# A change to a kernel

A Trainium2 kernel in Tile for eight cores. Each change is traced through the code before it is run; then its result is given, and at the end why.

## The inputs

From the reference program:

~~~python
kernel_name = 'mk_flamingo_gated_d1_seqx_r8_4635b0'
~~~

The reference program's inputs, by name, type and shape, before any split over the cores:

~~~text
x: bfloat16 [4, 256, 128]
ctx_1024: bfloat16 [4, 256, 128]
g_xattn: bfloat16 [1]
g_ffn: bfloat16 [1]
L0_xattn_igate_w: bfloat16 [8, 384]
L0_xattn_igate_b: bfloat16 [8]
L0_xattn_fgate_w: bfloat16 [8, 384]
L0_xattn_fgate_b: bfloat16 [8]
L0_xattn_ln_scale: bfloat16 [128]
L0_ffn_switch_w: bfloat16 [128, 8]
L0_ffn_switch_b: bfloat16 [8]
L0_ffn_w1: bfloat16 [8, 128, 512]
L0_ffn_b1: bfloat16 [8, 512]
L0_ffn_w2: bfloat16 [8, 512, 128]
L0_ffn_b2: bfloat16 [8, 128]
~~~

## The kernel

This version passes the check below.

~~~python
import numpy as np
import ml_dtypes
from concourse import bass, mybir
AF = mybir.ActivationFunctionType
ALU = mybir.AluOpType
AX = mybir.AxisListType
ET = mybir.EngineType
BF = mybir.dt.bfloat16
FH = mybir.dt.float16
F32 = mybir.dt.float32
P = 128
NH = 8
DH = 16
NEG = -1e30
OFF = -float(2.0 ** 99)
QS = 16.0
GRP = [list(range(8))]
def input_shard_spec():
    return {
        "x": (("core_a", "core_b"), None, None),
        "ctx_1024": (("core_a", "core_b"), None, None),
    }
def _const_a():
    i = np.arange(P)
    cols = [
        np.where(i[:, None] <= i[None, :], 0.0, NEG),
        np.repeat((i[:, None] // DH == np.arange(NH)[None, :]) * (0.25 / QS), DH + 1, axis=1),
        ((i[:, None] // DH) % 4 == np.arange(4)[None, :]) * (0.25 / QS),
        np.repeat(np.arange(8)[None, :], P, 0),
    ]
    return np.concatenate(cols, axis=1).astype(ml_dtypes.bfloat16)
def kernel(tc, ins, outs):
    nc = tc.nc
    out = outs[0]
    blob_a = nc.inline_tensor(_const_a(), name="blob_a")
    V, S, G, T = nc.vector, nc.scalar, nc.gpsimd, nc.tensor
    order = tc.manual_schedule(engines={ET.PE, ET.DVE, ET.Activation, ET.Pool, ET.SP})
    with tc.sbuf_pool(name="sb", bufs=1) as sb, tc.psum_pool(name="pa", bufs=1) as pa, order:
        def t(shape, dt, name):
            return sb.tile(shape, dt, name=name)
        X2 = t([P, 2, P], BF, "X2")
        C2 = t([P, 2, P], BF, "C2")
        Xo = t([P, P], BF, "Xo")
        Co = t([P, P], BF, "Co")
        FBr = t([P, 1], F32, "FBr")
        CA = t([P, blob_a.shape[1]], BF, "CA")
        W = t([16, 3, P], BF, "W")
        w1 = t([P, 8, 512], BF, "w1")
        w2 = t([P, 8, 4, P], BF, "w2")
        LNS = t([P, P], BF, "LNS")
        GG = t([P, 2], BF, "GG")
        sw = t([P, 8], BF, "sw")
        gbp = t([P, 16], BF, "gbp")
        swp = t([P, 8], BF, "swp")
        b1 = t([P, 512], BF, "b1")
        b2 = t([P, 8, P], BF, "b2")
        Ib = t([P, P], BF, "Ib")
        Ih = t([P, P], FH, "Ih")
        Iq = t([P, P], FH, "Iq")
        If = t([P, P], F32, "If")
        Uf = t([P, P], F32, "Uf")
        Lf = t([P, P], F32, "Lf")
        zb = t([P, 512], BF, "zb")
        zf = t([P, P], F32, "zf")
        onf = t([P, P], F32, "onf")
        nof = t([P, P], F32, "nof")
        on = t([P, P], BF, "on")
        FBt = t([P, 2], F32, "FBt")
        gP = t([P, 8], F32, "gP")
        pI = t([40, 8], BF, "pI")
        nI = t([40, 8], BF, "nI")
        pH = t([40, P], BF, "pH")
        nH = t([40, P], BF, "nH")
        MT = CA[:, 0:128]
        BD = CA[:, 128:264]
        HM = CA[:, 264:268]
        iota = CA[:, 268:276]
        Ahl = t([40, P], BF, "Ahl")
        Mb = t([40, P], BF, "Mb")
        AEb = t([40, 1], BF, "AEb")
        dA = t([40, 8], BF, "dA")
        vO = t([P, 8, DH + 1], FH, "vO")
        vP1 = t([P, 8, DH + 1], BF, "vP1")
        vP = t([P, 8, DH + 1], FH, "vP")
        chalf = t([P, 2], F32, "chalf")
        S.preload_act_table(AF.Softplus)
        nc.sync.dma_start(out=X2[:], in_=ins["x"][0].rearrange("(j p) d -> p j d", p=P))
        G.dma_start(out=W[0:8], in_=ins["L0_xattn_igate_w"].rearrange("h (a d) -> h a d", a=3))
        nc.sync.dma_start(out=C2[:], in_=ins["ctx_1024"][0].rearrange("(j p) d -> p j d", p=P))
        nc.sync.dma_start(out=W[8:16], in_=ins["L0_xattn_fgate_w"].rearrange("h (a d) -> h a d", a=3))
        V.memset(zb[:], 0.0)
        V.memset(gbp[:], 0.0)
        V.memset(zf[:], 0.0)
        V.memset(onf[:], 1.0)
        V.memset(nof[:], -1.0)
        V.memset(on[:], 1.0)
        V.memset(chalf[:], -0.5)
        V.memset(b1[:], 0.0)
        V.memzero(b2[:])
        V.memset(FBt[:, 0:1], OFF)
        V.memset(FBt[:, 1:2], 0.0)
        rV = V.snap(V.partition_id() % 2)
        G.affine_select(out=Ib[:], in_=zb[:, 0:P], pattern=[[-1, P]], compare_op=ALU.not_equal, fill=1.0,
                        base=0, channel_multiplier=1)
        nc.sync.dma_start(out=gbp[0:1, 0:8], in_=ins["L0_xattn_igate_b"][:].unsqueeze(0))
        nc.sync.dma_start(out=gbp[0:1, 8:16], in_=ins["L0_xattn_fgate_b"][:].unsqueeze(0))
        nc.sync.dma_start(out=CA[:], in_=blob_a[:, :])
        G.affine_select(out=If[:], in_=zf[:], pattern=[[-1, P]], compare_op=ALU.not_equal, fill=1.0,
                        base=0, channel_multiplier=1)
        G.affine_select(out=Lf[:], in_=nof[:], pattern=[[-1, P]], compare_op=ALU.is_gt, fill=0.0,
                        base=0, channel_multiplier=1)
        G.affine_select(out=Uf[:], in_=onf[:], pattern=[[1, P]], compare_op=ALU.is_ge, fill=0.0,
                        base=0, channel_multiplier=-1)
        nc.sync.dma_start(out=GG[:, 0:1], in_=ins["g_xattn"][:].unsqueeze(0).to_broadcast([P, 1]))
        nc.sync.dma_start(out=GG[:, 1:2], in_=ins["g_ffn"][:].unsqueeze(0).to_broadcast([P, 1]))
        nc.sync.dma_start(out=LNS[:], in_=ins["L0_xattn_ln_scale"][:].unsqueeze(0).to_broadcast([P, P]))
        V.tensor_scalar(Iq[:], Ib[:], QS, None, op0=ALU.mult)
        V.tensor_copy(out=FBr[:], in_=FBt[:, bass.ds(rV, 1)])
        V.memset(swp[:], 0.0)
        V.memset(Mb[:], 0.0)
        V.memset(Ahl[:], 0.0)
        V.memset(pI[:], 0.0)
        V.memset(AEb[:], 0.0)
        V.memset(dA[:], 0.0)
        V.memset(vO[:, :, DH:DH + 1], 1.0)
        V.memset(vP1[:, :, DH:DH + 1], 1.0)
        nc.sync.dma_start(out=w1[:], in_=ins["L0_ffn_w1"].rearrange("e d f -> d e f"))
        nc.sync.dma_start(out=b2[0:1], in_=ins["L0_ffn_b2"][:].unsqueeze(0))
        nc.sync.dma_start(out=b1[0:8], in_=ins["L0_ffn_b1"][:, :])
        nc.sync.dma_start(out=sw[:], in_=ins["L0_ffn_switch_w"][:, :])
        nc.sync.dma_start(out=swp[0:1], in_=ins["L0_ffn_switch_b"][:].unsqueeze(0))
        nc.sync.dma_start(out=w2[:], in_=ins["L0_ffn_w2"].rearrange("e (p c) d -> p e c d", c=4))
        trash = pa.tile([P, 512], F32, name="trash", tag="b7")
        def fill(n, w=512):
            for _ in range(n):
                T.matmul(trash[:, 0:w], zb[:, 0:P], zb[:, 0:w], start=True, stop=True)
        fill(4)
        st = t([P, 2, 6], F32, "st")
        mv = t([P, 2, 2], F32, "mv")
        rs = t([P, 2], F32, "rs")
        trx = pa.tile([P, 2, P], BF, name="trx", tag="b0")
        trc = pa.tile([P, 2, P], BF, name="trc", tag="b1")
        xT = t([P, 2, P], BF, "xT")
        cT = t([P, 2, P], BF, "cT")
        nm = t([16, 1], F32, "nm")
        junk = t([16, P], F32, "junk")
        Wc = t([16, P], BF, "Wc")
        wt = pa.tile([P, 2, 16], F32, name="wt", tag="b2")
        wT = t([P, 2, 16], BF, "wT")
        gq = pa.tile([P, 2, 16], F32, name="gq", tag="b3")
        gc = pa.tile([P, 2, 16], F32, name="gc", tag="b4")
        gcs = t([P, 2, 16], F32, "gcs")
        g = t([P, 2, 16], F32, "g")
        ve = t([P, 2], F32, "ve")
        Xs = [X2[:, 0], Xo[:]]
        Cs = [C2[:, 0], Co[:]]
        V.tensor_copy(out=Xo[:].unsqueeze(1), in_=X2[:, bass.ds(rV, 1), :])
        for j in range(2):
            T.transpose(trx[:, j], Xs[j], Ib[:])
        fill(1, 256)
        for j in range(2):
            V.bn_stats(st[:, j], Xs[j])
        V.tensor_copy(out=Co[:].unsqueeze(1), in_=C2[:, bass.ds(rV, 1), :])
        for j in range(2):
            V.bn_aggr(mv[:, j], st[:, j])
        V.tensor_scalar(ve[:], mv[:, :, 1], 1e-5, None, op0=ALU.add)
        G.tensor_tensor(rs[:], ve[:], chalf[:], op=ALU.pow)
        V.tensor_copy(out=xT[:], in_=trx[:])
        S.activation(junk[:], W[:, 0], AF.Identity, scale=-1.0 / P, accum_out=nm[:])
        for j in range(2):
            T.transpose(trc[:, j], Cs[j], Ib[:])
        V.tensor_copy(out=cT[:], in_=trc[:])
        T.matmul(wt[:, 1], W[:, 1], Ib[0:16, 0:16], start=True, stop=False)
        T.matmul(wt[:, 1], W[:, 2], Ib[0:16, 0:16], start=False, stop=True)
        T.matmul(wt[:, 0], W[:, 0], Ib[0:16, 0:16], start=True, stop=False)
        T.matmul(wt[:, 0], nm[:].to_broadcast([16, P]), If[0:16, 0:16], start=False, stop=True)
        S.copy(wT[:], wt[:])
        fill(1, 128)
        for j in range(2):
            T.matmul(gc[:, j], on[:], gbp[:], start=True, stop=False)
            T.matmul(gc[:, j], cT[:, j], wT[:, 1], start=False, stop=True)
        for j in range(2):
            T.matmul(gq[:, j], xT[:, j], wT[:, 0], start=True, stop=True)
        V.tensor_copy(out=gcs[:], in_=gc[:])
        for j in range(2):
            V.scalar_tensor_tensor(g[:, j], gq[:, j], rs[:, j:j + 1], gcs[:, j], op0=ALU.mult, op1=ALU.add)
        sp = t([P, 2, 8], F32, "sp")
        S.activation(sp[:], g[:, :, 8:16], AF.Softplus, scale=-1.0)
        S.preload_act_table_set("natural_log_exp_and_others")
        V.tensor_scalar(gP[:], g[:, 0, 0:8], FBr[:], None, op0=ALU.add)
        xn = t([P, P], FH, "xn")
        V.tensor_scalar(xn[:], Xo[:], mv[:, 1, 0:1], rs[:, 1:2], op0=ALU.subtract, op1=ALU.mult)
        V.tensor_copy(out=pI[0:8], in_=Ib[0:8, 0:8])
        V.tensor_copy(out=pI[32:40], in_=Ib[32:40, 32:40])
        V.tensor_scalar(nI[:], Ib[0:40, 0:8], -1.0, None, op0=ALU.mult)
        V.tensor_copy(out=pH[:].rearrange("p (h d) -> p h d", h=8), in_=pI[:].unsqueeze(2).to_broadcast([40, 8, DH]))
        V.tensor_copy(out=Ih[:], in_=Ib[:])
        V.tensor_scalar(nH[:], pH[:], -1.0, None, op0=ALU.mult)
        kM = t([P, 4, P], FH, "kM")
        G.tensor_tensor(kM[:], cT[:, 1].unsqueeze(1).to_broadcast([P, 4, P]),
                        HM.unsqueeze(2).to_broadcast([P, 4, P]), op=ALU.mult)
        G.tensor_copy(out=vO[:, :, 0:DH], in_=Co[:].rearrange("p (h d) -> p h d", h=8))
        G.tensor_copy(out=vP1[:, :, 0:DH], in_=C2[:, 0].rearrange("p (h d) -> p h d", h=8))
        aP = pa.tile([8, P], F32, name="aP", tag="b2")
        aO = pa.tile([8, P], F32, name="aO", tag="b1")
        lds = [pa.tile([P, 4, P], F32, name=f"ld{hh}", tag=f"b{5 + hh}") for hh in range(2)]
        for hh in range(2):
            T.matmul(lds[hh][:], Ib[:], MT.unsqueeze(1).to_broadcast([P, 4, P]), start=True, stop=False)
        fill(1, 256)
        T.matmul(aO[:], g[:, 1, 0:8], If[:], start=True, stop=False)
        T.matmul(aP[:], gP[:], If[:], start=True, stop=False)
        trq = pa.tile([P, P], F32, name="trq", tag="b0")
        T.matmul(trq[:], xn[:], Iq[:], start=True, stop=True)
        T.matmul(aP[:], sp[:, 0], Lf[:], start=False, stop=True)
        T.matmul(aO[:], sp[:, 1], Uf[:], start=False, stop=True)
        qT = t([P, P], FH, "qT")
        AP_ = t([8, 1], F32, "AP_")
        V.tensor_copy(out=qT[:], in_=trq[:])
        V.reduce_max(out=AP_[:], in_=aP[:], axis=AX.X)
        V.tensor_tensor_scan(Mb[0:8], zf[0:8], aO[:], AP_[:], op0=ALU.add, op1=ALU.max)
        G.tensor_scalar(dA[0:8], nI[0:8], AP_[:], 0.0, op0=ALU.mult, op1=ALU.add)
        G.tensor_copy(out=AEb[0:8], in_=AP_[:])
        V.tensor_copy(out=Ahl[0:8], in_=aO[:])
        V.tensor_tensor(Ahl[32:40], aO[:], Ahl[0:8], op=ALU.subtract)
        qkp = [pa.tile([P, 4, P], F32, name=f"qk{hh}", tag=f"b{3 + hh}") for hh in range(2)]
        eP = pa.tile([P, 8], F32, name="eP", tag="b0")
        wz = pa.tile([P, P + 8], F32, name="wz", tag="b2")
        for m in range(4):
            for hh in range(2):
                ps = slice(64 * hh, 64 * hh + 64)
                T.matmul(qkp[hh][:, m], kM[ps, m], qT[ps, :], start=True, stop=True)
        T.matmul(eP[:], Lf[:], sp[:, 0], start=True, stop=False)
        T.matmul(eP[:], If[:], gP[:], start=False, stop=False)
        T.matmul(wz[:, P:P + 8], Uf[:], sp[:, 1], start=True, stop=False)
        T.matmul(eP[:], on[0:40, :], dA[:], start=False, stop=True)
        for hh in range(2):
            for h in range(4):
                k = hh * 4 + h
                T.matmul(lds[hh][:, h], nI[:, k:k + 1].to_broadcast([40, P]), Mb[:], start=False, stop=False)
        T.matmul(wz[:, 0:P], nH[:], Mb[:], start=False, stop=False)
        T.matmul(wz[:, 0:P], pH[:], AEb[:].to_broadcast([40, P]), start=False, stop=False)
        T.matmul(wz[:, P:P + 8], Mb[:], nI[:], start=False, stop=True)
        for hh in range(2):
            T.matmul(lds[hh][:].rearrange("p h d -> p (h d)"), Ahl[:],
                     pI[:, hh * 4:hh * 4 + 4].unsqueeze(2).to_broadcast([40, 4, P]), start=False, stop=True)
        e2 = t([P, 2], F32, "e2")
        e3 = t([P, 2], F32, "e3")
        e4 = t([P, 2], F32, "e4")
        S.activation(e2[:], GG[:], AF.Exp, scale=2.0)
        G.tensor_scalar(e3[:], e2[:], 1.0, 0.0, op0=ALU.add, op1=ALU.add)
        ew = t([P, 8], F32, "ew")
        ez = t([P, P + 8], F32, "ez")
        Eb = t([P, 8, P], FH, "Eb")
        Cb = t([P, 8, P], FH, "Cb")
        qks = t([P, 8, P], FH, "qks")
        S.copy(qks[:, 0:4], qkp[0][:])
        S.activation(ew[:], eP[:], AF.Exp)
        S.activation(ez[:], wz[:], AF.Exp)
        for q in range(4):
            S.activation(Eb[:, 2 * q:2 * q + 2], lds[q // 2][:, (q % 2) * 2:(q % 2) * 2 + 2], AF.Exp)
        V.tensor_copy(out=qks[:, 4:8], in_=qkp[1][:])
        V.reciprocal(e4[:], e3[:])
        num = pa.tile([P, 8, DH + 1], F32, name="num", tag="b1")
        stp = pa.tile([P, 136], F32, name="stp", tag="b0")
        stb = t([P, 136], FH, "stb")
        qTw = t([P, P], FH, "qTw")
        em = t([P, 8], F32, "em")
        G.tensor_tensor(vP[:], vP1[:], ew[:].unsqueeze(2).to_broadcast([P, 8, DH + 1]), op=ALU.mult)
        G.tensor_scalar(em[:], ez[:, P:P + 8], 1e-6, 0.0, op0=ALU.add, op1=ALU.add)
        T.matmul(stp[:], C2[:, 0], vP[:].rearrange("p h d -> p (h d)"), start=True, stop=True)
        V.tensor_tensor(qTw[:], qT[:], ez[:, 0:P], op=ALU.mult)
        V.tensor_tensor(stb[:], stp[:], BD, op=ALU.mult)
        T.matmul(num[:].rearrange("p h d -> p (h d)"), qTw[:], stb[:], start=True, stop=False)
        for q in range(4):
            hs = slice(2 * q, 2 * q + 2)
            V.tensor_tensor(Cb[:, hs], Eb[:, hs], qks[:, hs], op=ALU.mult)
            for h in range(2 * q, 2 * q + 2):
                T.matmul(num[:, h], Cb[:, h], vO[:, h], start=False, stop=(h == 7))
        th = t([P, 2], F32, "th")
        gs = t([P, P], F32, "gs")
        dx = t([P, 8], F32, "dx")
        dn = t([P, 8], F32, "dn")
        rn = t([P, 8], F32, "rn")
        hb = t([P, 8, DH], F32, "hb")
        hf = hb[:].rearrange("p h d -> p (h d)")
        den = num[:, :, DH]
        G.tensor_scalar(th[:], e4[:], -2.0, 1.0, op0=ALU.mult, op1=ALU.add)
        G.tensor_scalar(gs[:], LNS[:], th[:, 0:1], 0.0, op0=ALU.mult, op1=ALU.add)
        V.scalar_tensor_tensor(dx[:], den, 1e-6, em[:], op0=ALU.add, op1=ALU.max)
        V.scalar_tensor_tensor(dn[:], den, 1e-6, dx[:], op0=ALU.subtract, op1=ALU.max, reverse0=True)
        V.reciprocal(rn[:], dn[:])
        V.tensor_tensor(hb[:], num[:, :, 0:DH], rn[:].unsqueeze(2).to_broadcast([P, 8, DH]), op=ALU.mult)
        def stats(src, n):
            s6 = t([P, 6], F32, f"s6{n}")
            m2 = t([P, 2], F32, f"m2{n}")
            lv = t([P, 1], F32, f"lv{n}")
            rr = t([P, 1], F32, f"rr{n}")
            V.bn_stats(s6[:], src)
            V.bn_aggr(m2[:], s6[:])
            S.activation(lv[:], m2[:, 1:2], AF.Ln, bias=1e-5)
            S.activation(rr[:], lv[:], AF.Exp, scale=-0.5)
            return m2, rr
        m2, rr = stats(hf, "h")
        hg = t([P, P], F32, "hg")
        x2 = t([P, P], F32, "x2")
        V.scalar_tensor_tensor(hg[:], hf, m2[:, 0:1], gs[:], op0=ALU.subtract, op1=ALU.mult)
        V.scalar_tensor_tensor(x2[:], hg[:], rr[:], Xo[:], op0=ALU.mult, op1=ALU.add)
        m3, r3 = stats(x2[:], "x")
        S.preload_act_table(AF.Gelu_apprx_tanh)
        tf = t([P, P], FH, "tf")
        V.tensor_scalar(tf[:], x2[:], m3[:, 0:1], r3[:], op0=ALU.subtract, op1=ALU.mult)
        trash2 = pa.tile([P, 512], F32, name="trash2", tag="b1")
        def fill2(n, w=512):
            for _ in range(n):
                T.matmul(trash2[:, 0:w], zb[:, 0:P], zb[:, 0:w], start=True, stop=True)
        hps = {}
        def bias1(e):
            hps[e] = pa.tile([P, 4, P], F32, name=f"hp{e}", tag=f"b{(3, 4, 5, 6, 7, 0)[e % 6]}")
            for c in range(4):
                T.matmul(hps[e][:, c], b1[:, c::4], Ib[:, e:e + 1].to_broadcast([P, P]), start=(c == 0),
                         stop=False)
        for e in range(6):
            bias1(e)
        fill2(5)
        trt = pa.tile([P, P], FH, name="trt", tag="b2")
        T.transpose(trt[:], tf[:], Ih[:])
        tT = t([P, P], FH, "tT")
        V.tensor_copy(out=tT[:], in_=trt[:])
        lg = pa.tile([P, 8], F32, name="lg", tag="b2")
        mx8 = t([P, 8], F32, "mx8")
        ix8 = t([P, 8], mybir.dt.uint32, "ix8")
        ixf = t([P, 1], F32, "ixf")
        oh = t([P, 8], F32, "oh")
        dl = t([P, 8], F32, "dl")
        el = t([P, 8], F32, "el")
        se = t([P, 1], F32, "se")
        s1 = t([P, 1], F32, "s1")
        tnh = t([P, 8], F32, "tnh")
        dm = t([P, 8], F32, "dm")
        rd = t([P, 8], F32, "rd")
        cf = t([P, 8], F32, "cf")
        lgs = t([P, 8], F32, "lgs")
        ob = t([P, P], BF, "ob")
        ges = {}
        def w1_bank(e):
            for c in range(4):
                T.matmul(hps[e][:, c], w1[:, e, c::4], tT[:], start=False, stop=(c == 3))
            ge = sb.tile([P, 4, P], BF, name=f"ge{e}", tag="ge", bufs=6)
            ges[e] = ge
            S.activation(ge[:], hps[e][:], AF.Gelu_apprx_tanh)
        def w2_bank(e):
            y = pa.tile([P, P], F32, name=f"y{e}", tag=f"b{(1, 2, 5, 6, 7, 0, 1, 2)[e]}")
            ys[e] = y
            T.matmul(y[:], on[:], b2[:, e], start=True, stop=False)
            for c in range(4):
                T.matmul(y[:], ges[e][:, c], w2[:, e, c], start=False, stop=(c == 3))
        state = {}
        def pick(e):
            a = ob if e == 7 else t([P, P], F32, f"acc{e}")
            V.scalar_tensor_tensor(a[:], ys[e][:], cf[:, e:e + 1], state["acc"][:], op0=ALU.mult, op1=ALU.add)
            state["acc"] = a
        ys = {}
        state["acc"] = x2
        w1_bank(0)
        T.matmul(lg[:], tT[:], sw[:], start=True, stop=False)
        T.matmul(lg[:], on[:], swp[:], start=False, stop=True)
        w1_bank(1)
        w1_bank(2)
        V.tensor_copy(out=lgs[:], in_=lg[:])
        V.max(out=mx8[:], in_=lgs[:])
        V.tensor_scalar(dl[:], lgs[:], mx8[:, 0:1], 0.5, op0=ALU.subtract, op1=ALU.mult)
        V.max_index(out=ix8[:], in_max=mx8[:], in_values=lgs[:])
        S.activation(tnh[:], dl[:], AF.Tanh)
        V.tensor_copy(out=ixf[:], in_=ix8[:, 0:1])
        V.tensor_scalar(oh[:], iota, ixf[:], th[:, 1:2], op0=ALU.is_equal, op1=ALU.mult)
        V.tensor_scalar(dm[:], tnh[:], -1.0, 1.0, op0=ALU.mult, op1=ALU.add)
        V.reciprocal(rd[:], dm[:])
        V.scalar_tensor_tensor(el[:], tnh[:], 1.0, rd[:], op0=ALU.add, op1=ALU.mult)
        V.reduce_sum(out=se[:], in_=el[:], axis=AX.X)
        V.reciprocal(s1[:], se[:])
        V.tensor_scalar(cf[:], oh[:], s1[:], None, op0=ALU.mult)
        w1_bank(3)
        w2_bank(0)
        w1_bank(4)
        bias1(6)
        w2_bank(1)
        w1_bank(5)
        bias1(7)
        w2_bank(2)
        w1_bank(6)
        w2_bank(3)
        w1_bank(7)
        for e in range(8):
            if e > 3:
                w2_bank(e)
            pick(e)
        every = t([P, 8, P], BF, "every")
        with tc.collective(replica_groups=GRP, shared_outs=[every[:]], sems=1) as cc:
            (recv,) = cc.sems
            cc.remote_dma_broadcast_einops(every[:], ob[:], remote_sem=recv, repeat="R p f -> S p R f")
            cc.wait_inc(recv, 16, acquire=[every[:]])
        nc.sync.dma_start(out=out[:, :, :].rearrange("b (h p) d -> p (b h) d", p=P), in_=every[:])
~~~

## The check

Each version is built for the chip and then run in the instruction-level simulator with its race detector on. The run must end, and the outputs must be finite and agree with the reference within bounds. A version can fail by a data race, a semaphore race, a deadlock, NaN or inf, wrong values, a read of memory that it has not written, or a refusal by the build. The simulator fills memory that was never written with NaN and refuses most reads of bytes that still belong to an earlier tile. Tile gives a tile its slot at its first write; tiles of one tag take their slots in the order in which the code first writes them, while other ready work may be reordered; a deadlock over slots is found when the kernel is built.

## Change 1, to the kernel above

~~~diff
--- before.py
+++ after.py
@@ -99,7 +99,6 @@
         V.memzero(b2[:])
         V.memset(FBt[:, 0:1], OFF)
         V.memset(FBt[:, 1:2], 0.0)
-        rV = V.snap(V.partition_id() % 2)
         G.affine_select(out=Ib[:], in_=zb[:, 0:P], pattern=[[-1, P]], compare_op=ALU.not_equal, fill=1.0,
                         base=0, channel_multiplier=1)
         nc.sync.dma_start(out=gbp[0:1, 0:8], in_=ins["L0_xattn_igate_b"][:].unsqueeze(0))
@@ -111,11 +110,11 @@
                         base=0, channel_multiplier=1)
         G.affine_select(out=Uf[:], in_=onf[:], pattern=[[1, P]], compare_op=ALU.is_ge, fill=0.0,
                         base=0, channel_multiplier=-1)
+        rG = G.snap(G.partition_id() % 2)
+        G.tensor_copy(out=FBr[:], in_=FBt[:, bass.ds(rG, 1)])
         nc.sync.dma_start(out=GG[:, 0:1], in_=ins["g_xattn"][:].unsqueeze(0).to_broadcast([P, 1]))
         nc.sync.dma_start(out=GG[:, 1:2], in_=ins["g_ffn"][:].unsqueeze(0).to_broadcast([P, 1]))
         nc.sync.dma_start(out=LNS[:], in_=ins["L0_xattn_ln_scale"][:].unsqueeze(0).to_broadcast([P, P]))
-        V.tensor_scalar(Iq[:], Ib[:], QS, None, op0=ALU.mult)
-        V.tensor_copy(out=FBr[:], in_=FBt[:, bass.ds(rV, 1)])
         V.memset(swp[:], 0.0)
         V.memset(Mb[:], 0.0)
         V.memset(Ahl[:], 0.0)
@@ -142,46 +141,46 @@
         trc = pa.tile([P, 2, P], BF, name="trc", tag="b1")
         xT = t([P, 2, P], BF, "xT")
         cT = t([P, 2, P], BF, "cT")
-        nm = t([16, 1], F32, "nm")
+        nm = t([16, 1], BF, "nm")
         junk = t([16, P], F32, "junk")
-        Wc = t([16, P], BF, "Wc")
         wt = pa.tile([P, 2, 16], F32, name="wt", tag="b2")
         wT = t([P, 2, 16], BF, "wT")
         gq = pa.tile([P, 2, 16], F32, name="gq", tag="b3")
         gc = pa.tile([P, 2, 16], F32, name="gc", tag="b4")
-        gcs = t([P, 2, 16], F32, "gcs")
         g = t([P, 2, 16], F32, "g")
         ve = t([P, 2], F32, "ve")
         Xs = [X2[:, 0], Xo[:]]
         Cs = [C2[:, 0], Co[:]]
-        V.tensor_copy(out=Xo[:].unsqueeze(1), in_=X2[:, bass.ds(rV, 1), :])
-        for j in range(2):
-            T.transpose(trx[:, j], Xs[j], Ib[:])
+        G.tensor_copy(out=Xo[:].unsqueeze(1), in_=X2[:, bass.ds(rG, 1), :])
+        G.tensor_copy(out=Co[:].unsqueeze(1), in_=C2[:, bass.ds(rG, 1), :])
+        T.transpose(trx[:, 0], Xs[0], Ib[:])
         fill(1, 256)
+        T.transpose(trx[:, 1], Xs[1], Ib[:])
+        T.transpose(trc[:, 0], Cs[0], Ib[:])
+        T.matmul(wt[:, 1], W[:, 1], Ib[0:16, 0:16], start=True, stop=False)
+        T.matmul(wt[:, 1], W[:, 2], Ib[0:16, 0:16], start=False, stop=True)
+        T.matmul(wt[:, 0], W[:, 0], Ib[0:16, 0:16], start=True, stop=False)
+        T.matmul(wt[:, 0], nm[:].to_broadcast([16, P]), Ib[0:16, 0:16], start=False, stop=True)
+        T.transpose(trc[:, 1], Cs[1], Ib[:])
+        fill(1, 384)
         for j in range(2):
             V.bn_stats(st[:, j], Xs[j])
-        V.tensor_copy(out=Co[:].unsqueeze(1), in_=C2[:, bass.ds(rV, 1), :])
-        for j in range(2):
             V.bn_aggr(mv[:, j], st[:, j])
         V.tensor_scalar(ve[:], mv[:, :, 1], 1e-5, None, op0=ALU.add)
         G.tensor_tensor(rs[:], ve[:], chalf[:], op=ALU.pow)
-        V.tensor_copy(out=xT[:], in_=trx[:])
-        S.activation(junk[:], W[:, 0], AF.Identity, scale=-1.0 / P, accum_out=nm[:])
-        for j in range(2):
-            T.transpose(trc[:, j], Cs[j], Ib[:])
+        with nc.allow_low_precision("the row mean only feeds a bf16 weight"):
+            S.activation(junk[:], W[:, 0], AF.Identity, scale=-1.0 / P, accum_out=nm[:])
+        S.copy(xT[:], trx[:])
+        S.copy(wT[:], wt[:])
         V.tensor_copy(out=cT[:], in_=trc[:])
-        T.matmul(wt[:, 1], W[:, 1], Ib[0:16, 0:16], start=True, stop=False)
-        T.matmul(wt[:, 1], W[:, 2], Ib[0:16, 0:16], start=False, stop=True)
-        T.matmul(wt[:, 0], W[:, 0], Ib[0:16, 0:16], start=True, stop=False)
-        T.matmul(wt[:, 0], nm[:].to_broadcast([16, P]), If[0:16, 0:16], start=False, stop=True)
-        S.copy(wT[:], wt[:])
-        fill(1, 128)
         for j in range(2):
             T.matmul(gc[:, j], on[:], gbp[:], start=True, stop=False)
             T.matmul(gc[:, j], cT[:, j], wT[:, 1], start=False, stop=True)
         for j in range(2):
             T.matmul(gq[:, j], xT[:, j], wT[:, 0], start=True, stop=True)
-        V.tensor_copy(out=gcs[:], in_=gc[:])
+        V.tensor_scalar(Iq[:], Ib[:], QS, None, op0=ALU.mult)
+        gcs = t([P, 2, 16], F32, "gcs")
+        S.copy(gcs[:], gc[:])
         for j in range(2):
             V.scalar_tensor_tensor(g[:, j], gq[:, j], rs[:, j:j + 1], gcs[:, j], op0=ALU.mult, op1=ALU.add)
         sp = t([P, 2, 8], F32, "sp")
@@ -357,20 +356,27 @@
         state = {}
         def pick(e):
             a = ob if e == 7 else t([P, P], F32, f"acc{e}")
-            V.scalar_tensor_tensor(a[:], ys[e][:], cf[:, e:e + 1], state["acc"][:], op0=ALU.mult, op1=ALU.add)
-            state["acc"] = a
+            if e == 1:
+                V.tensor_scalar(a[:], ys[e][:], cf[:, e:e + 1], None, op0=ALU.mult)
+            else:
+                V.scalar_tensor_tensor(a[:], ys[e][:], cf[:, e:e + 1], state[e % 2][:], op0=ALU.mult, op1=ALU.add)
+            state[e % 2] = a
+            if e == 6:
+                a = t([P, P], F32, "accs")
+                V.tensor_tensor(a[:], state[0][:], state[1][:], op=ALU.add)
+                state[1] = a
         ys = {}
-        state["acc"] = x2
+        state[0] = x2
         w1_bank(0)
         T.matmul(lg[:], tT[:], sw[:], start=True, stop=False)
         T.matmul(lg[:], on[:], swp[:], start=False, stop=True)
         w1_bank(1)
-        w1_bank(2)
         V.tensor_copy(out=lgs[:], in_=lg[:])
         V.max(out=mx8[:], in_=lgs[:])
         V.tensor_scalar(dl[:], lgs[:], mx8[:, 0:1], 0.5, op0=ALU.subtract, op1=ALU.mult)
         V.max_index(out=ix8[:], in_max=mx8[:], in_values=lgs[:])
         S.activation(tnh[:], dl[:], AF.Tanh)
+        w1_bank(2)
         V.tensor_copy(out=ixf[:], in_=ix8[:, 0:1])
         V.tensor_scalar(oh[:], iota, ixf[:], th[:, 1:2], op0=ALU.is_equal, op1=ALU.mult)
         V.tensor_scalar(dm[:], tnh[:], -1.0, 1.0, op0=ALU.mult, op1=ALU.add)
~~~

### Trace

1. The diff, hunk by hunk.
- Hunk 1 drops `rV` on the vector engine.
- Hunk 2 adds `rG` on GpSimd, moves the `FBr` copy there, and removes the early `Iq` write.
- Hunk 3 makes `nm` bf16, drops the unused `Wc`, and moves the `Xo` and `Co` copies to GpSimd. It reorders the transposes into `trx` (b0) and `trc` (b1) and the matmuls into `wt` (b2), and changes a fill to width 384. It moves `xT` and `gcs` to the scalar engine, moves the `Iq` write later, and puts the `nm` activation after the `wt` matmuls.
- Hunk 4 splits the accumulation into `state[0]` and `state[1]`, and moves `w1_bank(2)` below the `tnh` activation.

2. Register move. `G.tensor_copy(out=FBr[:], in_=FBt[:, bass.ds(rG, 1)])` reads `FBt`. Both its columns are written earlier by `V.memset(FBt[:, 0:1], OFF)` and `V.memset(FBt[:, 1:2], 0.0)`. With rG in {0, 1} the slice stays inside two columns. Does any `rV` survive? The four uses (its definition, `FBr`, `Xo`, `Co`) are all removed or rewritten. `FBr` is first read by `V.tensor_scalar(gP[:], ...)`, far later. Closed.

3. `Xo` and `Co` on GpSimd. `X2` and `C2` are SBUF tiles, bf16 to bf16, loaded by DMAs earlier in the code, so GpSimd may read them. `T.transpose(trx[:, 1], Xs[1], Ib[:])` follows the `Xo` copy in the code, and `T.transpose(trc[:, 1], Cs[1], Ib[:])` follows the `Co` copy. `V.bn_stats(st[:, 1], Xs[1])` also comes after its producer. GpSimd later runs `pow` on `ve`, which needs `bn_aggr`, which needs `Xo`, already copied earlier on the same queue. No cycle there.

4. The `Iq` move. Its new write, `V.tensor_scalar(Iq[:], Ib[:], QS, ...)`, stands after the `gq` matmuls. Its only reader is `T.matmul(trq[:], xn[:], Iq[:], ...)`, well below. Closed by code order.

5. Who writes `nm` before the tensor engine reads it? The changed code, in order:
`T.matmul(wt[:, 0], W[:, 0], Ib[0:16, 0:16], start=True, stop=False)`
`T.matmul(wt[:, 0], nm[:].to_broadcast([16, P]), Ib[0:16, 0:16], start=False, stop=True)`
then `T.transpose(trc[:, 1], ...)`, `fill(1, 384)`, the `bn_stats` loop, `ve`, `rs`, and only then
`S.activation(junk[:], W[:, 0], AF.Identity, scale=-1.0 / P, accum_out=nm[:])`.
In the earlier version the activation preceded the matmul. `nm` is `t([16, 1], BF, "nm")`, from a pool with bufs=1 and its own name. Could an earlier line fill it? The memsets cover `zb`, `gbp`, `zf`, `onf`, `nof`, `on`, `chalf`, `b1`, `b2`, `FBt`, `swp`, `Mb`, `Ahl`, `pI`, `AEb`, `dA` and the ones columns of `vO` and `vP1`. None covers `nm`, and no DMA targets it. The activation is its only writer.

6. Could the dependency tracker turn this into matmul-after-activation anyway? Dependencies come from the access history as the code is traced. At the matmul, the history of `nm` holds no write, so there is nothing to wait for. The later activation then sees a prior read and must wait for the matmul, a write-after-read edge. The recorded order is therefore read first, write second, and no schedule respecting it gives the matmul the row mean. The first write, which would give the tile its slot, has not happened either.

7. What the read yields: 16 partitions of one bf16 element, broadcast to 128 columns as the stationary operand. The bytes were never written under that name, so the simulator holds NaN there or treats the tile as holding none of its own data. If the read were let through, NaN would enter `wt[:, 0]`, then `wT[:, 0]`, `gq`, `g`, and everything downstream. The read of unwritten memory comes before any such output.

8. `nm` as an operand otherwise: bf16 stationary against bf16 `Ib` is a consistent pair. The bf16 accumulator output sits in `nc.allow_low_precision`, so a low-precision check has its permission.

9. The `wt` bank. `wt[:, 1]` opens and finishes its two matmuls before `wt[:, 0]` starts. The second `start=True` clears the bank's written bits, not its data, as the Trainium skill's PSUM page states. Nothing accumulates into `wt[:, 1]` afterwards. `S.copy(wT[:], wt[:])` follows all four. Closed.

10. Moved PSUM evacuations: `S.copy(xT[:], trx[:])` and `S.copy(gcs[:], gc[:])` are scalar reads of PSUM into SBUF, allowed by the PSUM page. On the scalar queue the order is activation, `xT`, `wT`, `gcs`, `sp`. `gcs` needs `gc`, which needs `cT` from the vector engine and `wT` already issued. No cycle is visible. The `trc` transposes write two halves of b1 before `V.tensor_copy(out=cT[:], in_=trc[:])`.

11. The accumulation. e=0: acc0 = y0·cf0 + x2 into `state[0]`. e=1: a plain product into `state[1]`, so the missing key is never read. e=2, 4, 6 extend the even chain; e=3, 5 the odd one. At e=6, `accs` = acc6 + acc5 goes into `state[1]`. e=7 has e % 2 = 1 and reads `accs`, writing `ob`. All eight terms and `x2` appear once. Each `tensor_scalar` or fused operation has one PSUM input, `ys[e]`. Closed.

12. `w1_bank(2)` after `tnh`: the tensor queue still runs bank 0, `lg`, bank 1, bank 2. On the scalar queue, `tnh` now precedes the third Gelu and waits on the vector chain from `lg`, which does not depend on bank 2. Closed.

13. Weighing. The reordered copies, the split chain and the bank uses hold. The one fault is certain on every schedule: the `nm` matmul is placed ahead of the only line that writes `nm`. The forecast is a read of never-written memory, met before NaN reaches an output.

Verdict before the run: it reads memory that it has not written, or goes out of bounds (chance of passing: 3 in 100).

### Result

The version read memory that it had not written, or went out of bounds.

~~~text
concourse.bass_interp.WorkerFailure: Worker process crashed during simulation: 1 (exit code 1), 2 (exit code 1), 3 (exit code 1), 4 (exit code 1), 5 (exit code 1), 6 (exit code 1), 8 (exit code 1)
Worker 1 raised RuntimeError: Attempt to read data for sbuf tensor nm_202 (id: 52) accessed memory that's uninitialized
(The other workers' errors are in this exception's `raised`, and on stderr.)
~~~

## Trying a fix

Step 5 found it. In Worker 1's error, nm_202 (id: 52) is the tile `nm`, which the second `wt[:, 0]` matmul reads before the `accum_out=nm[:]` activation writes it. The repair must restore write before read. Moving the activation up keeps the change's matmul order.

~~~diff
--- before.py
+++ after.py
@@ -154,4 +154,6 @@
         G.tensor_copy(out=Xo[:].unsqueeze(1), in_=X2[:, bass.ds(rG, 1), :])
         G.tensor_copy(out=Co[:].unsqueeze(1), in_=C2[:, bass.ds(rG, 1), :])
+        with nc.allow_low_precision("the row mean only feeds a bf16 weight"):
+            S.activation(junk[:], W[:, 0], AF.Identity, scale=-1.0 / P, accum_out=nm[:])
         T.transpose(trx[:, 0], Xs[0], Ib[:])
         fill(1, 256)
@@ -169,6 +171,4 @@
         V.tensor_scalar(ve[:], mv[:, :, 1], 1e-5, None, op0=ALU.add)
         G.tensor_tensor(rs[:], ve[:], chalf[:], op=ALU.pow)
-        with nc.allow_low_precision("the row mean only feeds a bf16 weight"):
-            S.activation(junk[:], W[:, 0], AF.Identity, scale=-1.0 / P, accum_out=nm[:])
         S.copy(xT[:], trx[:])
         S.copy(wT[:], wt[:])
~~~

The matmul now finds the activation's write of `nm` and waits for it. The activation needs only the DMAs into `W`, and its place on the scalar queue is unchanged, so no cycle arises. No tile or byte is added. What remains is what the stop hid: the bf16 row mean, the GpSimd copies and the split sum. The bf16 rounding is small beside that of `wT`, so a pass is likely. Chance of passing: 89 in 100.

The patched version passed the check.

The run confirms that the write of `nm` now comes before its read and that nothing the stop had hidden fails the check; the patched version was not run on a chip. The patch cures the fault. The matmul's wait on the activation is needed order, and the bf16 `nm`, the moved copies and the matmul order all stay. The same two lines directly above the `nm` matmul would also serve.

## Why change 1 failed

Tile takes dependencies from the accesses in the order in which the code records them, so a later write never feeds an earlier read. The rule comes from the kernel's language and the code. Before the change the activation stood above the matmul, which gave a write-then-read edge.

A chip would be harmed: by the code, the matmul would use leftover SBUF bytes as the mean term of the gate weights. No chip run shows it.

The trace in hindsight. The forecast was right, and steps 5 and 6 decided it. Step 10 is false where it has the `trc` transposes write "two halves of b1": they write the two halves of `trc`, which takes 512 of the bank's 2048 bytes per partition; nothing turned on it. Step 7 left open whether the read would yield NaN or be refused; the message settles that it is refused as uninitialized. The pass of the patched version also bears out, in the simulator, the moved copies, the bf16 `nm` and the split sum of steps 3, 8 and 11, though no run tested any of them alone.

To carry over. When lines of a Tile kernel are reordered, check for each operand whose reads or writes move that the write it needs, here one through `accum_out=`, is still traced above the read; Tile will not reorder a later write ahead of it.
